# A change to a kernel

A Trainium2 kernel in raw Bass. Each change is traced through the code before it is run; then its result is given, and at the end why.

## The inputs

From the reference program:

~~~python
kernel_name = 'mk_flamingo_gated_d1_seqx_r8_8a0301'
~~~

The reference program's inputs, by name, type and shape:

~~~text
x: float32 [128, 64, 128]
ctx_1024: float32 [128, 64, 128]
g_xattn: float32 [1]
g_ffn: float32 [1]
L0_xattn_W_q: float32 [128, 128]
L0_xattn_b_q: float32 [128]
L0_xattn_W_k: float32 [128, 128]
L0_xattn_b_k: float32 [128]
L0_xattn_W_v: float32 [128, 128]
L0_xattn_b_v: float32 [128]
L0_xattn_W_o: float32 [128, 128]
L0_xattn_b_o: float32 [128]
L0_ffn_w_red: float32 [128, 16]
L0_ffn_wg: float32 [8, 16]
L0_ffn_W1: float32 [8, 128, 256]
L0_ffn_b1: float32 [8, 256]
L0_ffn_W2: float32 [8, 256, 128]
L0_ffn_b2: float32 [8, 128]
~~~

## The kernel

This version passes the check below. Parts that the changes do not touch are left out, as marked.

~~~python
from contextlib import ExitStack
import concourse.bass as bass
from concourse import mybir
ALU = mybir.AluOpType
ACT = mybir.ActivationFunctionType
F32 = mybir.dt.float32
BF16 = mybir.dt.bfloat16
U32 = mybir.dt.uint32
I32 = mybir.dt.int32
AX_X = mybir.AxisListType.X
P = 128
D = 128
H = 16
DK = D // H
S = 64
B = 128
N = B * S
CU = 4
CT = CU * P
NC = N // CT
NU = N // P
# ... lines 22 to 24 left out
ISC = float(DK) ** -0.5
NE = 8
# ... lines 27 to 30 left out
RW = D + 16
DX = D + NE
R_RSTD, R_MEAN, R_GATE, R_ID = DX, DX + 1, DX + 2, DX + 3
# ... lines 34 to 50 stand in the diff
    return peak_slot(g) + (0 if late(g) else 1)
def count_slot(g):
    return GROUPS[g][1] + (13 if late(g) else 17)
def gated_block(nc, x, ctx_in, g_xattn, g_ffn, W_q, b_q, W_k, b_k, W_v, b_v, W_o, b_o, w_red, wg, W1, b1, W2, b2, out):
    es = ExitStack()
    with es:
        def sb(name, shape, dt=F32):
            return es.enter_context(nc.sbuf_tensor(name, shape, dt))
        def pb(name, shape, dt=F32):
            return es.enter_context(nc.psum_tensor(name, shape, dt))
        def sem(name):
            return es.enter_context(nc.semaphore(name))
# ... lines 63 to 66 left out
        b2_parts = nc.dram_tensor("b2_parts", [3, NE * D], BF16, kind="Internal").ap()
        ident = sb("ident", [P, P])
# ... lines 69 to 75 stand in the diff
        gx, tg, gf, tgf = (sb(n, [P, 1]) for n in ("gx", "tg", "gf", "tgf"))
        wo4 = sb("wo4", [P, 2, 2, DX])
# ... lines 78 to 101 left out
        XR = sb("XR", [P, NU, RW])
# ... lines 103 to 119 left out
        V = [sb(f"V{i}", [P, CU, H, 32]) for i in range(3)]
# ... lines 121 to 126 left out
        rank, ebase = sb("rank", [P, NE]), sb("ebase", [P, NE])
        base = [sb(f"base{i}", [P, NE]) for i in range(len(GROUPS))]
# ... lines 129 to 131 left out
        ex, ey, ky = (sb(n, [P, gn, NE]) for n in ("ex", "ey", "ky"))
# ... lines 133 to 140 left out
        ti = sb("ti", [P, 2, NE], I32)
# ... lines 142 to 151 left out
        m0, m1, m2 = (pb(n, [P, 512]) for n in ("m0", "m1", "m2"))
        x_in = [sem(f"x_in{i}") for i in range(3)]
        c_in = [sem(f"c_in{i}") for i in range(2)]
# ... lines 155 to 161 stand in the diff
            sem(n) for n in ("nrm_ok", "wgn_ok", "wred_ps", "wgn_ps", "wgT_ok", "wc_ps", "wc_ok"))
        bhl_ok = sem("bhl_ok")
        chain = sem("chain")
        st_ok, mv_ok, ve_ok, rstd_ok, xn_ok, xb_ok = (
            sem(n) for n in ("st_ok", "mv_ok", "ve_ok", "rstd_ok", "xn_ok", "xb_ok"))
        xT_ps, cT_ps, xT_sb, cT_sb = (sem(n) for n in ("xT_ps", "cT_ps", "xT_sb", "cT_sb"))
        q_ps, k_ps, v_ps = (sem(n) for n in ("q_ps", "k_ps", "v_ps"))
        qb_ok, qf_ok, kb_ok, kT_ok, v_ok = (sem(n) for n in ("qb_ok", "qf_ok", "kb_ok", "kT_ok", "v_ok"))
        kd_in = [sem(f"kd_in{i}") for i in range(2)]
        qd_in = [sem(f"qd_in{i}") for i in range(3)]
        md_ok = sem("md_ok")
        imask_ok, swap_ok, swap_ps, wo4_ok = (sem(n) for n in ("imask_ok", "swap_ok", "swap_ps", "wo4_ok"))
        s1_ps, mx_ok, mT_ps, mS_ok, s2_ps, pt_ok = (sem(n) for n in ("s1_ps", "mx_ok", "mT_ps", "mS_ok", "s2_ps", "pt_ok"))
        pv_ps, rec_ok, ot_ok, x1_ok = (sem(n) for n in ("pv_ps", "rec_ok", "ot_ok", "x1_ok"))
        gst_ok, gmv_ok, g_stat, g_rstd, g_pay, xw_ps, xwT_ok, xwt_ps, lgx_ok = (
            sem(n) for n in ("gst_ok", "gmv_ok", "g_stat", "g_rstd", "g_pay", "xw_ps", "xwT_ok", "xwt_ps", "lgx_ok"))
        wt_ps, wt_ok, woc_ps, woc_ok, woc_sw, wox_ok, std_ok, peak_ok = (
# ... lines 179 to 185 stand in the diff
        f_xn, f_tr, f_xT, f_h, f_g, f_gtr, f_gT, f_o, f_out = (
            sem(n) for n in ("f_xn", "f_tr", "f_xT", "f_h", "f_g", "f_gtr", "f_gT", "f_o", "f_out"))
# ... lines 188 to 191 left out
            return slice(32 * t, 32 * t + 32), slice(S * b, S * b + S)
        def tokens(n, b):
# ... lines 194 to 209 stand in the diff
            return range(i, min(i + 4, T1 if i < T1 else NT))
        block = es.enter_context(nc.Block())
        @block.sync
        def _(sp):
            def load_x(c):
                sp.dma_start(XC[c % 3][:, :, :], x_t[:, CU * c:CU * c + CU]).then_inc(x_in[c % 3], 16)
            def load_c(c):
                sp.dma_start(C[c % 2][:, :, :], c_t[:, CU * c:CU * c + CU]).then_inc(c_in[c % 2], 16)
# ... lines 218 to 223 stand in the diff
            sp.dma_start(wgs[:, :], wg).then_inc(w_in, 16)
            load_c(1)
            load_x(2)
            sp.dma_start(bw[:, :], b2.rearrange("e (a b) -> (e a) b", b=8)).then_inc(we_in, 16)
            def weights(s):
                for e in range(2 * s - 2, 2 * s):
                    if 1 <= s < 5:
                        sp.dma_start(w1[:, e], W1[e]).then_inc(w1_in, 16)
                        sp.dma_start(w1l[:, e], W1[e, D - 1:D, :].to_broadcast([P, HID])).then_inc(w1_in, 16)
# ... lines 233 to 275 left out
            def record(i):
# ... lines 277 to 279 left out
                if first_of_four(i):
                    row_of.update(zip(four(i), nc.values_load_multi_w_load_instructions(
                        row[0:1, four(i).start:four(i).stop], (mybir.EngineType.SP,), min_val=0, max_val=NE * ROWS,
# ... lines 283 to 289 stand in the diff
                if i == NB:
                    sp.wait_ge(bpos_ok, 1)
                if (i - NB) % 2 == 0 and 0 <= e < NE:
                    r = sp.value_load(bpos[0:1, e:e + 1], min_val=0, max_val=NE * ROWS)
# ... lines 294 to 300 stand in the diff
            for q in range(NB):
# ... lines 302 to 308 stand in the diff
            nc.gpsimd.affine_select(out=ident[:, :], in_=ident[:, :], compare_op=ALU.not_equal, fill=1.0, base=0,
                                    pattern=[[-1, P]], channel_multiplier=1).then_inc(ident_ok, 1)
# ... lines 311 to 317 left out
            def with_bias(c):
                nc.gpsimd.tensor_tensor(X[:, CU * c:CU * c + CU, :], XC[c % 3][:, :, :],
                                        tgbo[:, :].rearrange("p (o d) -> p o d", o=1).to_broadcast([P, CU, D]),
# ... lines 321 to 329 left out
            def gate_norm(c):
# ... lines 331 to 333 left out
                nc.gpsimd.tensor_copy(XR[:, CU * c:CU * c + CU, R_MEAN], gmv[:, :, 0])
                nc.gpsimd.tensor_copy(XR[:, CU * c:CU * c + CU, R_RSTD], grstd[:, :]).then_inc(g_pay, 1)
            def fold_bias(half):
                pool.wait_ge(w1_in, 16 * 2 * NE)
                r = slice(NE // 2 * half, NE // 2 * half + NE // 2)
                nc.gpsimd.tensor_tensor(w1[:, r, :], w1[:, r, :], w1l[:, r, :], ALU.subtract).then_inc(w1_ok, 1)
            def send(first, last):
                for u in range(first, last):
                    for g in range(len(GROUPS)):
                        if u == GROUPS[g][0]:
# ... lines 344 to 360 stand in the diff
                nc.gpsimd.memset(blank[:, :], 0.0)
                nc.gpsimd.memset(XR[:, :, R_ID + 1:RW], 0.0)
                nc.gpsimd.memset(b2s[:, :, :].bitcast(U32), 0)
                nc.gpsimd.memset(pick[:, :].bitcast(U32), 0)
                for e in range(NE):
                    nc.gpsimd.memset(rank[:, e:e + 1], float(NE - e))
                    nc.gpsimd.memset(ebase[:, e:e + 1], float(ROWS * e))
                nc.gpsimd.iota(tile_i[:, :], pattern=[[1, T1]], base=0, channel_multiplier=0)
                nc.gpsimd.iota(pos[:, :].bitcast(I32), pattern=[[P, NU]], base=0, channel_multiplier=1).then_inc(pstep, 1)
                pool.wait_ge(pstep, 2)
                nc.gpsimd.affine_select(out=tri[:, :], in_=tri[:, :], compare_op=ALU.is_gt, fill=0.0, base=0,
# ... lines 372 to 374 left out
                nc.gpsimd.tensor_copy(XR[:, :, R_ID].bitcast(I32), pos[:, :].bitcast(I32))
                nc.gpsimd.memset(blank[:, R_ID:R_ID + 1].bitcast(I32), N).then_inc(const_ok, 1)
                pool.wait_ge(const_ok, 1)
                pool.dma_start(records[NE * ROWS:NE * ROWS + P, :], blank[:, :]).then_inc(fill_out, 16)
            def spread(c):
# ... lines 380 to 384 left out
                nc.gpsimd.tensor_tensor(MD[c % 2][:, :, :],
                                        mS[c % 2][:, :].rearrange("p (o t) -> p o t", o=1).to_broadcast([P, HI, P]),
                                        imask[:, :].rearrange("p (i o) -> p i o", o=1).to_broadcast([P, HI, P]),
                                        ALU.mult).then_inc(md_ok, 1)
            sent = 0
            for s in range(NC + 4):
                if 2 <= s < NC + 2:
                    spread(s - 2)
                before, behind = sends.get(s, (0, 0))
                if before:
                    send(sent, sent + before)
                if s == 1:
# ... lines 397 to 411 stand in the diff
                    in_=fo[q][:, :], in_offset=None, bounds_check=N - 1, oob_is_err=False).then_inc(scat[q], 16)
        @block.scalar
        def _(act):
            act.dma_start(wk[:, :], W_k).then_inc(qk_in, 16)
# ... lines 416 to 425 stand in the diff
                                     w[:, :].rearrange("p (t i d) -> p t d i", t=RT, d=DK), ACT.Copy).then_inc(perm_ok, 1)
            for i in range(2):
# ... lines 428 to 437 stand in the diff
                    act.wait_ge(v_ps, s)
                nc.scalar.activation(cT[:, :], m1[:, :], ACT.Copy).then_inc(cT_sb, 1)
            def keys(s):
                act.wait_ge(k_ps, s + 1)
# ... lines 442 to 447 stand in the diff
            for k in range(SLOTS):
                s, j = k // CU, k % CU
                n = k - LAG2
                if 0 <= n < NU:
                    act.wait_ge(s2_ps, n + 1)
                    act.wait_ge(mx_ok, min(k - LAG1 + 1, NU))
                    if n >= 2:
                        act.wait_ge(pv_ps, pv_turn(n - 2 + LAGV))
                    nc.scalar.activation(PT[n % 2][:, :, :].rearrange("p (t i) q -> p t (i q)", t=RT), sc[:, :, 256:512],
# ... lines 457 to 462 stand in the diff
                    if s >= 2:
# ... lines 464 to 469 stand in the diff
                if j == 0 and 1 <= s < NC:
# ... lines 471 to 476 stand in the diff
                        act.wait_ge(s1_ps, CU * (s - 1))
                    nc.scalar.activation(qb[s % 2][:, :], m0[:, :], ACT.Identity, bias=b16[:, 0:1], scale=ISC).then_inc(qb_ok, 1)
                    if s >= 1:
                        act.wait_ge(qd_in[(s - 1) % 3], 16 * HI * ((s - 1) // 3 + 1))
                    nc.scalar.activation(Qf[:, :], m0[:, :], ACT.Identity, bias=b16[:, 0:1], scale=ISC).then_inc(qf_ok, 1)
                if j == 3 and s < NC:
                    act.wait_ge(v_ps, s + 1)
                    if s < 3:
                        act.wait_ge(zero_p, s + 1)
                    else:
                        act.wait_ge(pv_ps, pv_turn(CU * (s - 3) + CU - 1 + LAGV))
                    for b in range(2):
                        r = slice(S * b, S * b + S)
                        i = nc.scalar.activation(V[s % 3][r, :, :, DK * b:DK * b + DK].rearrange("p u h d -> p (u h) d"),
                                                 m1[r, :].rearrange("p (a d) -> p a d", d=DK), ACT.Copy)
                    i.then_inc(v_ok, 1)
                if j == 0 and 2 <= s < NC + 2:
# ... lines 494 to 496 left out
                    nc.scalar.activation(mS[s % 2][:, :], m2[:, 0:P], ACT.Copy, scale=-1.0).then_inc(mS_ok, 1)
                if j == 3 and 1 <= s < NC + 1:
                    act.wait_ge(xw_ps, s)
                    if s >= 2:
# ... lines 501 to 510 stand in the diff
                    if k >= 2:
                        act.wait_ge(f_h, k - 1)
                    nc.scalar.activation(fxT[k % 2][:, :], sc[:, k % 2, 0:P], ACT.Copy).then_inc(f_xT, 1)
                if k >= 1:
                    i = k - 1
                    act.wait_ge(f_h, i + 1)
# ... lines 517 to 522 stand in the diff
            def link(i):
                vc[0] += 1
                i.then_inc(chain, 1)
                dve.wait_ge(chain, vc[0])
            link(nc.vector.memset(kz[:, :], 0.0))
            nc.vector.memset(kz[0:S, 16:16 + DK], 1.0)
            nc.vector.memset(kz[S:P, 16 + DK:32], 1.0).then_inc(kz_ok, 1)
# ... lines 530 to 566 left out
            dve.wait_ge(w_in, 16 * NWI)
            nc.vector.tensor_copy(bvb[:, :], bvc[:, 0:1].to_broadcast([P, D])).then_inc(bvb_ok, 1)
# ... lines 569 to 587 left out
            def make_wo():
                iv = ident[:, :].rearrange("p (a x d) -> p a x d", x=2, d=DK)
                sv = swap[:, :].rearrange("p (a x d) -> p a x d", x=2, d=DK)
                nc.vector.tensor_copy(sv[:, :, 0, :], iv[:, :, 1, :])
                nc.vector.tensor_copy(sv[:, :, 1, :], iv[:, :, 0, :]).then_inc(swap_ok, 1)
                for b in range(2):
                    i = nc.vector.tensor_reduce(bmask[:, b:b + 1], iv[:, :, b, :], mybir.AxisListType.XY, ALU.add)
                link(i)
                for b in range(2):
                    nc.vector.tensor_scalar(wo4[:, b, b, 0:D], wo[:, :], bmask[:, b:b + 1], None, ALU.mult)
            def make_wo_end():
                dve.wait_ge(swap_ps, 1)
                for b in range(2):
                    i = nc.vector.tensor_scalar(wo4[:, b, 1 - b, 0:D], pv[:, 0:D], bmask[:, b:b + 1], None, ALU.mult)
                i.then_inc(wo4_ok, 1)
# ... lines 603 to 607 left out
            def reduced_weights():
                dve.wait_ge(wred_ps, 1)
                link(nc.vector.tensor_copy(wredT[:, :], m2[0:GD, 0:P]))
                link(nc.vector.tensor_reduce(wmean[:, 0:1], wredT[:, :], AX_X, ALU.add))
                link(nc.vector.tensor_scalar_mul(wmean[:, 1:2], wmean[:, 0:1], 1.0 / D))
                nc.vector.tensor_scalar(wredT[:, :], wredT[:, :], wmean[:, 1:2], None, ALU.subtract).then_inc(wgT_ok, 1)
                dve.wait_ge(wgn_ps, 1)
                nc.vector.tensor_copy(wgT[:, :], m2[0:GD, P:P + NE]).then_inc(wgT_ok, 1)
            def gate_weights_end():
                dve.wait_ge(wc_ps, 1)
                nc.vector.tensor_copy(wc[:, 0:NE], m2[:, 0:NE]).then_inc(wc_ok, 1)
# ... lines 619 to 639 left out
            def split_biases():
                dve.wait_ge(we_in, 16)
                link(nc.vector.tensor_copy(bhl[:, 0, :], bw[:, :]))
                link(nc.vector.tensor_tensor(br[:, 0, :], bw[:, :], bhl[:, 0, :], ALU.subtract))
                link(nc.vector.tensor_copy(bhl[:, 1, :], br[:, 0, :]))
                link(nc.vector.tensor_tensor(br[:, 1, :], br[:, 0, :], bhl[:, 1, :], ALU.subtract))
                nc.vector.tensor_copy(bhl[:, 2, :], br[:, 1, :]).then_inc(bhl_ok, 1)
            def gate_stat(c):
                dve.wait_ge(x1_ok, CU * c + CU)
                for u in range(CU):
                    i = nc.vector.bn_stats(gst[:, u, :], X[:, CU * c + u, :])
                i.then_inc(gst_ok, 1)
            def gate_stat_sum(c):
                dve.wait_ge(gst_ok, c + 1)
                if c >= 1:
                    dve.wait_ge(g_pay, c)
                for u in range(CU):
                    i = nc.vector.bn_aggr(gmv[:, u, :], gst[:, u, :])
                i.then_inc(gmv_ok, 1)
                dve.wait_ge(gmv_ok, c + 1)
                nc.vector.tensor_scalar_add(gve[:, :], gmv[:, :, 1], EPS).then_inc(g_stat, 1)
# ... lines 661 to 664 left out
            def route_peak(g):
                f, l = GROUPS[g]
                m = l - f
                e_, c_ = ex[:, 0:m, :], col[:, :, 0:m]
                dve.wait_ge(x1_ok, l)
                link(nc.vector.tensor_tensor(e_, XR[:, f:l, D:DX], per_expert(clog[:, :], m), ALU.add))
                link(nc.vector.tensor_reduce(c_[:, 0], e_, AX_X, ALU.max))
                nc.vector.tensor_tensor(e_, e_, wide(c_[:, 0], m), ALU.subtract).then_inc(peak_ok, 1)
            def route_pick(g):
                f, l = GROUPS[g]
                m = l - f
                e_, k_, c_ = ex[:, 0:m, :], ky[:, 0:m, :], col[:, :, 0:m]
                dve.wait_ge(peak_ok, g + 1)
                link(nc.vector.tensor_single_scalar(k_, e_, 0.0, ALU.is_equal))
                link(nc.vector.tensor_tensor(k_, k_, per_expert(rank[:, :], m), ALU.mult))
                link(nc.vector.tensor_reduce(c_[:, 1], k_, AX_X, ALU.max))
                nc.vector.tensor_tensor(oh[:, f:l, :], k_, wide(c_[:, 1], m), ALU.is_equal).then_inc(oh_ok, 1)
            def route_count(g, counts):
                dve.wait_ge(cnt_ps, g + 1)
                m = GROUPS[g][1] - GROUPS[g][0]
                nc.vector.tensor_copy(cnt[:, 0:m + 1, :].rearrange("p u e -> p (u e)"), counts[:, 0:(m + 1) * NE]).then_inc(cnt_rd, 1)
            def route_place(g):
                f, l = GROUPS[g]
                m = l - f
                k_, c_ = ky[:, 0:m, :], col[:, :, 0:m]
                start = base[g - 1] if g else ebase
                dve.wait_ge(cnt_rd, g + 1)
                nc.vector.tensor_tensor(base[g][:, :], cnt[:, m, :], start[:, :], ALU.add)
                link(nc.vector.tensor_tensor(k_, cnt[:, 0:m, :], per_expert(start[:, :], m), ALU.add))
                link(nc.vector.tensor_tensor(k_, k_, oh[:, f:l, :], ALU.mult))
                link(nc.vector.tensor_reduce(c_[:, 2], k_, AX_X, ALU.add))
                nc.vector.tensor_copy(pos[:, f:l], c_[:, 2]).then_inc(pos_ok, 1)
            def route_scale(g):
                f, l = GROUPS[g]
                m = l - f
                e_ = ex[:, 0:m, :]
                dve.wait_ge(g_pay, l // CU)
                nc.vector.tensor_tensor(e_, e_, XR[:, f:l, R_RSTD:R_RSTD + 1].to_broadcast([P, m, NE]), ALU.mult).then_inc(diff_ok, 1)
            def route_gate(g):
                f, l = GROUPS[g]
                m = l - f
                c_ = col[:, :, 0:m]
                dve.wait_ge(ex_ok, g + 1)
                link(nc.vector.tensor_reduce(c_[:, 3], ey[:, 0:m, :], AX_X, ALU.add))
                link(nc.vector.reciprocal(c_[:, 4], c_[:, 3]))
                nc.vector.tensor_scalar(XR[:, f:l, R_GATE], c_[:, 4], tgf[:, 0:1], None, ALU.mult).then_inc(gate_ok, 1)
# ... lines 711 to 720 left out
            def tile_experts(first, count, ends):
                cm = cmpt[:, 0:count, :]
                link(nc.vector.tensor_tensor(cm, ends.rearrange("p (o e) -> p o e", o=1).to_broadcast([P, count, NE]),
                                             tile_no[:, 0:count].rearrange("p (t o) -> p t o", o=1).to_broadcast([P, count, NE]),
                                             ALU.is_le))
                link(nc.vector.tensor_reduce(rsum[:, 0:count], cm, AX_X, ALU.add))
                nc.vector.tensor_scalar_min(eid[:, first:first + count], rsum[:, 0:count], float(NE - 1)).then_inc(eid_ok, 1)
            def tile_rows(first, count, jumps, shift):
                cm = cmpt[:, 0:count, :]
                link(nc.vector.tensor_tensor(cm, cm, jumps.rearrange("p (o e) -> p o e", o=1).to_broadcast([P, count, NE]),
                                             ALU.mult))
                link(nc.vector.tensor_scalar(rowf[:, 0:count], tile_no[:, 0:count], float(P), shift, ALU.mult, ALU.add))
                dve.wait_ge(eid_ok, 1 if first == 0 else 2)
                link(nc.vector.tensor_reduce(rsum[:, 0:count], cm, AX_X, ALU.add))
                link(nc.vector.tensor_tensor(rowf[:, 0:count], rowf[:, 0:count], rsum[:, 0:count], ALU.add))
                nc.vector.tensor_scalar_min(row[:, first:first + count], rowf[:, 0:count], float(NE * ROWS)).then_inc(row_ok, 1)
# ... lines 737 to 743 stand in the diff
                    running(1, 2)
                if part == 2:
                    nc.vector.memset(edge[:, 0:1], 0.0)
                    link(nc.vector.tensor_scalar_min(edge[:, 1:NE + 1], tl[:, 2, :], float(T1)))
                    link(nc.vector.tensor_scalar(tl[:, 4, :], tl[:, 0, :], float(-P), float(ROWS), ALU.mult, ALU.add))
                    link(nc.vector.tensor_tensor(tl[:, 5, :], edge[:, 1:NE + 1], edge[:, 0:NE], ALU.subtract))
                if part == 3:
                    tile_experts(0, T1, tl[:, 2, :])
                if part == 4:
                    tile_rows(0, T1, tl[:, 4, :], 0.0)
            def rest_tiles(part):
                if part == 0:
                    link(nc.vector.tensor_tensor(ti[:, 0, :], base[LAST][:, :], ebase[:, :], ALU.subtract))
                    nc.vector.tensor_copy(bpos[:, :], base[LAST][:, :]).then_inc(bpos_ok, 1)
                    link(nc.vector.tensor_single_scalar(ti[:, 0, :], ti[:, 0, :], P - 1, ALU.add))
                if part == 1:
                    whole(ti[:, 0, :], 6)
                    link(nc.vector.tensor_tensor(tl[:, 6, :], tl[:, 6, :], tl[:, 5, :], ALU.subtract))
                if part == 2:
                    link(nc.vector.tensor_copy(tl[:, 7, :], tl[:, 6, :]))
                    link(nc.vector.tensor_tensor(tl[:, 9, 0:NE - 1], tl[:, 5, 1:NE], tl[:, 5, 0:NE - 1], ALU.subtract))
                    link(nc.vector.tensor_tensor(tl[:, 9, 0:NE - 1], tl[:, 9, 0:NE - 1], tl[:, 6, 0:NE - 1], ALU.subtract))
                if part == 3:
                    running(7, 8)
                if part == 4:
                    nc.vector.memset(tl[:, 9, NE - 1:NE], float(NE * ROWS))
                    link(nc.vector.tensor_scalar(tl[:, 9, 0:NE - 1], tl[:, 9, 0:NE - 1], float(P), float(ROWS), ALU.mult, ALU.add))
                    link(nc.vector.tensor_scalar(tl[:, 4, 0:1], tl[:, 5, 0:1], float(P), None, ALU.mult))
                if part == 5:
                    tile_experts(T1, T2, tl[:, 8, :])
                if part == 6:
                    tile_rows(T1, T2, tl[:, 9, :], tl[:, 4, 0:1])
# ... lines 776 to 781 stand in the diff
                    x_logits(s - 2)
                if 0 <= n < NU:
# ... lines 784 to 791 left out
                if 0 <= n < NU:
                    dve.wait_ge(pv_ps, pv_turn(k))
                    nc.vector.reciprocal(rec[:, :], pv[:, P:2 * P]).then_inc(rec_ok, 1)
                n = k - LAGO
# ... lines 796 to 802 left out
                if 0 <= n < NU:
                    dve.wait_ge(rec_ok, n + 1)
                    nc.vector.tensor_tensor(OT[n % 2][:, :], pv[:, 0:P], rec[:, :], ALU.mult).then_inc(ot_ok, 1)
                if j == 0 and 2 <= s + 1 < NC:
                    stat(s + 1)
                if j == 1 and 2 <= s + 1 < NC:
                    stat_sum(s + 1)
                for c in gate_st.get(k, ()):
                    gate_stat(c)
                for c in gate_mv.get(k, ()):
                    gate_stat_sum(c)
                if k == 1:
# ... lines 815 to 836 stand in the diff
                    route_pick(pick_at[k])
                if k - 1 in count_at:
                    route_place(count_at[k - 1])
# ... lines 840 to 847 stand in the diff
                if i >= 2:
                    dve.wait_ge(f_tr, i - 1)
                nc.vector.tensor_scalar(fx[p][:, 0:D - 1], rr[q][:, 0:D - 1], rr[q][:, R_MEAN:R_MEAN + 1], rr[q][:, R_RSTD:R_RSTD + 1],
                                        ALU.subtract, ALU.mult).then_inc(f_xn, 1)
# ... lines 852 to 857 left out
            def f_end(i):
# ... lines 859 to 861 left out
                    dve.wait_ge(scat[q], 16 * (i // NB))
                nc.vector.scalar_tensor_tensor(out=fo[q][:, :], in0=(m0, m1)[i % 2][:, 0:D], scalar=rr[q][:, R_GATE:R_GATE + 1],
                                               in1=rr[q][:, 0:D], op0=ALU.mult, op1=ALU.add).then_inc(f_out, 1)
            f_norm(0)
# ... lines 866 to 877 stand in the diff
        def _(pe):
            def setup_attention():
                pe.wait_ge(brow_ok, 1)
                pe.wait_ge(pstep, 1)
                for g in range(2):
                    i = nc.tensor.matmul(m2[:, g:g + 1], browp[0:1, g, :], one[0:1, 0:1], start=True, stop=True)
                i.then_inc(bcol_ps, 1)
            def setup_out():
                pe.wait_ge(bvb_ok, 1)
                pe.wait_ge(b16_ok, 1)
                nc.tensor.matmul(m2[:, 128:128 + D], bvb[:, :], wo[:, :], start=True, stop=True).then_inc(bvo_ps, 1)
            def setup_wo():
                pe.wait_ge(swap_ok, 1)
                nc.tensor.matmul(pv[:, 0:D], swap[:, :], wo[:, :], start=True, stop=True).then_inc(swap_ps, 1)
            def setup_gate():
                pe.wait_ge(w_in, 16 * NWI)
                pe.wait_ge(tgbo_ok, 1)
                nc.tensor.transpose(m2[0:GD, 0:P], wred[:, :], ident[:, :]).then_inc(wred_ps, 1)
                pe.wait_ge(wgn_ok, 1)
                nc.tensor.transpose(m2[0:GD, P:P + NE], wgn[:, :], ident[0:NE, 0:NE]).then_inc(wgn_ps, 1)
# ... lines 898 to 912 left out
            def setup_gate_end():
                pe.wait_ge(wgT_ok, 2)
                nc.tensor.matmul(m2[:, 0:NE], wredT[:, :], wgT[:, :], start=True, stop=True).then_inc(wc_ps, 1)
# ... lines 916 to 948 left out
            def scores(k):
                n = k - LAG2
                if 0 <= n < NU:
# ... lines 952 to 961 left out
                    pe.wait_ge(mx_ok, min(k - LAG1, NU))
                    scores2(n)
            def count(g, o):
                f, l = GROUPS[g]
                m = l - f
                pe.wait_ge(oh_ok, g + 1)
                nc.tensor.matmul(o[:, 0:m * NE], tri[:, :], oh[:, f:l, :].rearrange("p u e -> p (u e)"), start=True, stop=False,
                                 skip_group_check=True)
                for u in range(m):
                    i = nc.tensor.matmul(o[:, (u + 1) * NE:(m + 1) * NE].rearrange("p (w e) -> p w e", e=NE), ones[:, :],
                                         oh[:, f + u:f + u + 1, :].to_broadcast([P, m - u, NE]), start=False, stop=(u == m - 1),
                                         skip_group_check=True)
                i.then_inc(cnt_ps, 1)
# ... lines 975 to 982 stand in the diff
                    pe.wait_ge(ot_ok, min(no + 1, NU))
                last = None
                if 0 <= n < NU:
# ... lines 986 to 989 left out
                    vf = V[c % 3][:, :, :, :].rearrange("p u h r -> p (u h r)")
# ... lines 991 to 1012 left out
            def x_logits(c):
# ... lines 1014 to 1017 left out
                for u in range(CU):
                    i = nc.tensor.matmul(m2[32 * u:32 * u + 32, P:2 * P], wc[:, :], xT[c % 2][:, P * u:P * u + P],
# ... lines 1020 to 1027 left out
            for k in range(SLOTS):
                s, j = k // CU, k % CU
                scores(k)
                peaks(k)
# ... lines 1032 to 1039 stand in the diff
                        pe.wait_ge(v_ok, s)
                    for u in range(CU):
# ... lines 1042 to 1047 stand in the diff
                        pe.wait_ge(qf_ok, s)
                    for u in range(CU):
                        i = nc.tensor.transpose(m0[:, P * u:P * u + P], xn[:, u, :], ident[:, :])
                    i.then_inc(xT_ps, 1)
                if j == 0 and 2 <= s < NC + 2:
                    pe.wait_ge(xwT_ok, s - 1)
                    nc.tensor.transpose(m2[:, 2 * P:3 * P], xwT[:, :], ident[:, :]).then_inc(xwt_ps, 1)
                    pe.wait_ge(mx_ok, CU * (s - 1))
                    nc.tensor.transpose(m2[:, 0:P], mx[s % 2][:, :, :].rearrange("p t r -> p (t r)"),
                                        ident[:, :]).then_inc(mT_ps, 1)
                if j == 1 and 1 <= s < NC:
                    keys(s)
                if j == 2 and s < NC:
                    pe.wait_ge(xT_sb, s + 1)
                    if k - 1 in count_at:
                        pe.wait_ge(cnt_rd, count_at[k - 1] + 1)
                    nc.tensor.matmul(m0[:, :], wqp[:, :], xT[s % 2][:, :], start=True, stop=True).then_inc(q_ps, 1)
                if j == 3 and s < NC:
                    pe.wait_ge(kb_ok, s + 1)
                    pe.wait_ge(kT_ok, s + 1)
                    for u in range(CU):
                        i = nc.tensor.matmul(m1[:, D * u:D * u + D], cT[:, P * u:P * u + P], wv[:, :], start=True, stop=True,
                                             skip_group_check=True)
# ... lines 1071 to 1086 stand in the diff
                    pe.wait_ge(qf_ok, min(s, NC))
                    count(count_at[k], m0)
# ... lines 1089 to 1095 left out
            def f_expert(k):
                e_of[k] = nc.values_load(eid[0:1, k:k + 1], (mybir.EngineType.PE,), min_val=0, max_val=NE - 1,
                                         skip_runtime_bounds_check_because="a count of experts, cut at the last one")
# ... lines 1099 to 1121 left out
            for k in range(NT + 3):
                if k == T1:
# ... lines 1124 to 1127 left out
                    f_hidden(k - 1)
                if k < NT:
# ... lines 1130 to 1135 stand in the diff
        "L0_xattn_W_v", "L0_xattn_b_v", "L0_xattn_W_o", "L0_xattn_b_o", "L0_ffn_w_red", "L0_ffn_wg",
        "L0_ffn_W1", "L0_ffn_b1", "L0_ffn_W2", "L0_ffn_b2"]
# ... lines 1138 to 1152 left out
~~~

## The check

Each version is built for the chip and then run in the instruction-level simulator with its race detector on. The run must end, and the outputs must be finite and agree with the reference within bounds. A version can fail by a data race, a semaphore race, a deadlock, NaN or inf, wrong values, a read of memory that it has not written, or a refusal by the build. The simulator fills memory that was never written with NaN and refuses most reads of bytes that still belong to an earlier tile.

## Change 1, to the kernel above

~~~diff
--- before.py
+++ after.py
@@ -34,17 +34,18 @@
 ROWS = N + P
 NB = 16
 LAG1, LAG2, LAGV, LAGO = 4, 10, 11, 12
-GROUPS = [(0, 16), (16, 32), (32, 44), (44, 52), (52, 64)]
-T1 = (GROUPS[-1][0] * P - NE * (P - 1)) // P
+GROUPS = [(0, 16), (16, 32), (32, 44), (44, 52), (52, 60), (60, 64)]
+LAST, LISTED = len(GROUPS) - 1, len(GROUPS) - 3
+EARLY = GROUPS[LISTED][1]
+T1 = (EARLY * P - NE * (P - 1)) // P
 T2 = NT - T1
-SLOTS = NU + LAGO + 3
+SLOTS = NU + LAGO
 def x1_slot(c):
     return CU * c + CU - 1 + LAGO
 def gate_slots(c):
-    first = x1_slot(c) + 1
-    return (first, first) if c == NC - 1 else (first, first + 1)
+    return x1_slot(c) + 1, x1_slot(c) + 2
 def late(g):
-    return GROUPS[g][1] + 17 >= NU
+    return GROUPS[g][1] + 20 >= NU
 def peak_slot(g):
     return GROUPS[g][1] + (12 if late(g) else 14)
 def pick_slot(g):
@@ -69,7 +70,7 @@
         wq, wk, wv, wo = (sb(n, [P, D]) for n in ("wq", "wk", "wv", "wo"))
         wqp, wkp = sb("wqp", [P, D]), sb("wkp", [P, D])
         brow, browp = sb("brow", [1, 2, D]), sb("browp", [1, 2, D])
-        one = sb("one", [1, 1])
+        one, warm = sb("one", [1, 1]), sb("warm", [1, 1])
         b16 = sb("b16", [P, 2])
         bvc, bvb = sb("bvc", [P, 1]), sb("bvb", [P, D])
         bo, tgbo = sb("bo", [P, D]), sb("tgbo", [P, D])
@@ -155,7 +156,7 @@
         qk_in, w_in = sem("qk_in"), sem("w_in")
         we_in, bp_out, bs_in, w1_in, w1_ok = (sem(n) for n in ("we_in", "bp_out", "bs_in", "w1_in", "w1_ok"))
         ident_ok, const_ok, zero_v, zero_p = sem("ident_ok"), sem("const_ok"), sem("zero_v"), sem("zero_p")
-        pstep = sem("pstep")
+        pstep, one_ok = sem("pstep"), sem("one_ok")
         kz_ok, perm_ok, brow_ok, bvb_ok, sel_ok = (sem(n) for n in ("kz_ok", "perm_ok", "brow_ok", "bvb_ok", "sel_ok"))
         bcol_ps, b16_ok, tg_ok, bvo_ps, tgbo_ok = (sem(n) for n in ("bcol_ps", "b16_ok", "tg_ok", "bvo_ps", "tgbo_ok"))
         nrm_ok, wgn_ok, wred_ps, wgn_ps, wgT_ok, wc_ps, wc_ok = (
@@ -179,7 +180,7 @@
             sem(n) for n in ("wt_ps", "wt_ok", "woc_ps", "woc_ok", "woc_sw", "wox_ok", "std_ok", "peak_ok"))
         diff_ok, ex_ok, oh_ok, cnt_ps, cnt_rd, pos_ok, gate_ok = (
             sem(n) for n in ("diff_ok", "ex_ok", "oh_ok", "cnt_ps", "cnt_rd", "pos_ok", "gate_ok"))
-        rec_out, fill_out, blank_out = sem("rec_out"), sem("fill_out"), sem("blank_out")
+        rec_out, rec_late, fill_out, blank_out = (sem(n) for n in ("rec_out", "rec_late", "fill_out", "blank_out"))
         eid_ok, row_ok, bpos_ok = sem("eid_ok"), sem("row_ok"), sem("bpos_ok")
         r_in = [sem(f"r_in{i}") for i in range(NB)]
         scat = [sem(f"scat{i}") for i in range(NB)]
@@ -194,16 +195,16 @@
             u = n % CU
             return slice(P * u + S * b, P * u + S * b + S)
         gate_st, gate_mv = {}, {}
-        for c in range(NC):
+        for c in range(NC - 1):
             a, m = gate_slots(c)
             gate_st.setdefault(a, []).append(c)
             gate_mv.setdefault(m, []).append(c)
-        peak_at = {peak_slot(g): g for g in range(len(GROUPS))}
-        pick_at = {pick_slot(g): g for g in range(len(GROUPS))}
-        count_at = {count_slot(g): g for g in range(len(GROUPS))}
-        sends = {9: (0, 4), 10: (3, 3), 11: (3, 3), 13: (0, 4), 14: (3, 3), 15: (2, 4), 16: (6, 6), 17: (4, 4)}
+        peak_at = {peak_slot(g): g for g in range(LAST)}
+        pick_at = {pick_slot(g): g for g in range(LAST)}
+        count_at = {count_slot(g): g for g in range(LAST)}
+        sends = {9: (0, 4), 10: (3, 3), 11: (3, 3), 13: (0, 4), 14: (3, 3), 15: (6, 4), 16: (4, 4), 17: (4, 4), 18: (0, 3), 19: (0, 5)}
         f_bank = (pv, m2)
-        LAST = len(GROUPS) - 1
+        last_count = m0[:, 2 * P:2 * P + (GROUPS[LAST][1] - GROUPS[LAST][0] + 1) * NE]
         def first_of_four(i):
             return (i if i < T1 else i - T1) % 4 == 0
         def four(i):
@@ -218,6 +219,10 @@
             load_x(0)
             load_c(0)
             load_x(1)
+            sp.dma_start(wv[:, :], W_v).then_inc(w_in, 16)
+            sp.dma_start(wo[:, :], W_o).then_inc(w_in, 16)
+            sp.dma_start(gx[:, :], g_xattn.rearrange("(o n) -> o n", o=1).to_broadcast([P, 1])).then_inc(w_in, 16)
+            sp.dma_start(gf[:, :], g_ffn.rearrange("(o n) -> o n", o=1).to_broadcast([P, 1])).then_inc(w_in, 16)
             sp.dma_start(bvc[:, :], b_v.rearrange("(n o) -> n o", o=1)).then_inc(w_in, 16)
             sp.dma_start(bo[:, :], b_o.rearrange("(o n) -> o n", o=1).to_broadcast([P, D])).then_inc(w_in, 16)
             sp.dma_start(wred[:, :], w_red).then_inc(w_in, 16)
@@ -283,7 +288,7 @@
                         skip_runtime_bounds_check_because="a count of rows, cut at the blank block's first")[1]))
                 sp.dma_start(rr[q][:, :], records[bass.ds(row_of.pop(i), P), :]).then_inc(r_in[q], 16)
             sp.wait_ge(row_ok, 1)
-            sp.wait_ge(rec_out, 16 * GROUPS[LAST][0])
+            sp.wait_ge(rec_out, 16 * EARLY)
             for i in range(T1):
                 record(i)
                 e = (i - NB) // 2
@@ -294,7 +299,7 @@
                     sp.dma_start(records[bass.ds(r, P), :], blank[:, :]).then_inc(blank_out, 16)
             sp.wait_ge(fill_out, 16)
             sp.wait_ge(blank_out, 16 * NE)
-            sp.wait_ge(rec_out, 16 * NU)
+            sp.wait_ge(rec_late, 16 * (NU - EARLY))
             sp.wait_ge(row_ok, 2)
             for i in range(T1, NT):
                 record(i)
@@ -302,7 +307,7 @@
                 sp.wait_ge(scat[q], 16 * ((NT - 1 - q) // NB + 1))
         @block.gpsimd
         def _(pool):
-            nc.gpsimd.memset(one[:, :], 1.0)
+            nc.gpsimd.memset(one[:, :], 1.0).then_inc(one_ok, 1)
             nc.gpsimd.memset(mhalf[:, :], -0.5)
             nc.gpsimd.memset(ident[:, :], 0.0).then_inc(pstep, 1)
             pool.wait_ge(pstep, 1)
@@ -344,17 +349,16 @@
                             pool.wait_ge(pos_ok, g + 1)
                             pool.wait_ge(gate_ok, g + 1)
                     nc.gpsimd.indirect_dma_start(out=records, out_offset=bass.IndirectOffsetOnAxis(ap=pos[:, u:u + 1], axis=0),
-                                                 in_=XR[:, u, :], in_offset=None).then_inc(rec_out, 16)
+                                                 in_=XR[:, u, :], in_offset=None).then_inc(rec_out if u < EARLY else rec_late, 16)
             nc.gpsimd.memset(V[0][:, :, :, :], 0.0).then_inc(zero_p, 1)
+            nc.gpsimd.memset(V[1][:, :, :, :], 0.0).then_inc(zero_p, 1)
             deviation(0)
-            nc.gpsimd.memset(V[1][:, :, :, :], 0.0).then_inc(zero_p, 1)
             deviation(1)
             pool.wait_ge(nrm_ok, 1)
             nc.gpsimd.tensor_tensor(nrm[:, 1:2], nrm[:, 0:1], nrm[:, 3:4], ALU.pow).then_inc(nrm_ok, 1)
             pool.wait_ge(tgbo_ok, 1)
             with_bias(0)
             with_bias(1)
-            nc.gpsimd.memset(V[2][:, :, :, :], 0.0).then_inc(zero_p, 1)
             def constants():
                 nc.gpsimd.memset(tri[:, :], 1.0)
                 nc.gpsimd.memset(ones[:, :], 1.0)
@@ -397,15 +401,18 @@
                     constants()
                 if 2 <= s + 1 < NC:
                     norm(s + 1)
+                if s == 1:
+                    nc.gpsimd.memset(V[2][:, :, :, :], 0.0).then_inc(zero_p, 1)
                 if s >= 4:
                     gate_norm(s - 4)
                 if 6 <= s < 8:
                     fold_bias(s - 6)
                 send(sent + before, sent + before + behind)
                 sent += before + behind
-            send(*GROUPS[LAST])
             for i in range(NT):
                 q = i % NB
+                if i == 6:
+                    send(*GROUPS[LAST])
                 pool.wait_ge(f_out, i + 1)
                 nc.gpsimd.indirect_dma_start(
                     out=out_rows, out_offset=bass.IndirectOffsetOnAxis(ap=rr[q][:, R_ID:R_ID + 1].bitcast(U32), axis=0),
@@ -416,10 +423,8 @@
             act.dma_start(wq[:, :], W_q).then_inc(qk_in, 16)
             for i, b_ in enumerate((b_q, b_k)):
                 act.dma_start(brow[:, i, :], b_.rearrange("(o n) -> o n", o=1)).then_inc(qk_in, 16)
-            act.dma_start(wv[:, :], W_v).then_inc(w_in, 16)
-            act.dma_start(wo[:, :], W_o).then_inc(w_in, 16)
-            act.dma_start(gx[:, :], g_xattn.rearrange("(o n) -> o n", o=1).to_broadcast([P, 1])).then_inc(w_in, 16)
-            act.dma_start(gf[:, :], g_ffn.rearrange("(o n) -> o n", o=1).to_broadcast([P, 1])).then_inc(w_in, 16)
+            act.wait_ge(one_ok, 1)
+            nc.scalar.activation(warm[:, :], one[:, :], ACT.Copy)
             act.wait_ge(qk_in, 16 * NQK)
             for w, wp in ((wk, wkp), (wq, wqp)):
                 nc.scalar.activation(wp[:, :].rearrange("p (t d i) -> p t d i", t=RT, d=DK),
@@ -428,10 +433,15 @@
                 b_ = nc.scalar.activation(browp[:, i, :].rearrange("o (t d i) -> o t d i", t=RT, d=DK),
                                           brow[:, i, :].rearrange("o (t i d) -> o t d i", t=RT, d=DK), ACT.Copy)
             b_.then_inc(brow_ok, 1)
-            act.wait_ge(bcol_ps, 1)
-            nc.scalar.mul(b16[:, 0:1], m2[:, 0:1], ISC)
-            nc.scalar.activation(b16[:, 1:2], m2[:, 1:2], ACT.Copy).then_inc(b16_ok, 1)
-            act.wait_ge(b16_ok, 1)
+            def bias_columns():
+                act.wait_ge(bcol_ps, 1)
+                nc.scalar.mul(b16[:, 0:1], m2[:, 0:1], ISC)
+                nc.scalar.activation(b16[:, 1:2], m2[:, 1:2], ACT.Copy).then_inc(b16_ok, 1)
+                act.wait_ge(b16_ok, 1)
+            def gate_exp(g):
+                m = GROUPS[g][1] - GROUPS[g][0]
+                act.wait_ge(diff_ok, g + 1)
+                nc.scalar.activation(ey[:, 0:m, :], ex[:, 0:m, :], ACT.Exp).then_inc(ex_ok, 1)
             def turned_context(s):
                 act.wait_ge(cT_ps, s + 1)
                 if s >= 1:
@@ -442,6 +452,7 @@
                 if s >= 1:
                     act.wait_ge(kd_in[(s - 1) % 2], 16 * HI * ((s - 1) // 2 + 1))
                 nc.scalar.activation(kb[:, :], m1[:, :], ACT.Identity, bias=b16[:, 1:2]).then_inc(kb_ok, 1)
+            def keys_turned(s):
                 if s >= 3:
                     act.wait_ge(s2_ps, CU * (s - 2))
                 nc.scalar.activation(kT[s % 3][:, :], m1[:, :], ACT.Identity, bias=b16[:, 1:2]).then_inc(kT_ok, 1)
@@ -457,6 +468,7 @@
                                          ACT.Exp).then_inc(pt_ok, 1)
                 if k == 0:
                     turned_context(0)
+                    bias_columns()
                     keys(0)
                 if j == 0 and s < NC:
                     act.wait_ge(xT_ps, s + 1)
@@ -464,6 +476,7 @@
                         act.wait_ge(xw_ps, s - 1)
                     nc.scalar.activation(xT[s % 2][:, :], m0[:, :], ACT.Copy).then_inc(xT_sb, 1)
                 if k == 0:
+                    keys_turned(0)
                     act.wait_ge(w_in, 16 * NWI)
                     nc.scalar.activation(tg[:, :], gx[:, :], ACT.Tanh)
                     nc.scalar.activation(tgf[:, :], gf[:, :], ACT.Tanh).then_inc(tg_ok, 1)
@@ -471,6 +484,7 @@
                     turned_context(s)
                 if j == 1 and 1 <= s < NC:
                     keys(s)
+                    keys_turned(s)
                 if j == 2 and s < NC:
                     act.wait_ge(q_ps, s + 1)
                     if s >= 2:
@@ -501,10 +515,7 @@
                         act.wait_ge(xwt_ps, s - 1)
                     nc.scalar.activation(xwT[:, :], m2[:, P:2 * P], ACT.Copy).then_inc(xwT_ok, 1)
                 if k - 1 in count_at:
-                    g = count_at[k - 1]
-                    m = GROUPS[g][1] - GROUPS[g][0]
-                    act.wait_ge(diff_ok, g + 1)
-                    nc.scalar.activation(ey[:, 0:m, :], ex[:, 0:m, :], ACT.Exp).then_inc(ex_ok, 1)
+                    gate_exp(count_at[k - 1])
             for k in range(NT + 1):
                 if k < NT:
                     act.wait_ge(f_tr, k + 1)
@@ -517,6 +528,8 @@
                     if i >= 2:
                         act.wait_ge(f_gtr, i - 1)
                     nc.scalar.activation(fg[i % 2][:, :], sc[:, 2 + i % 2, 0:HID], ACT.Gelu).then_inc(f_g, 1)
+                if k == 6:
+                    gate_exp(LAST)
         @block.vector
         def _(dve):
             vc = [0]
@@ -737,7 +750,7 @@
             def whole_tiles(part):
                 if part == 0:
                     dve.wait_ge(const_ok, 1)
-                    link(nc.vector.tensor_tensor(ti[:, 0, :], base[LAST - 1][:, :], ebase[:, :], ALU.subtract))
+                    link(nc.vector.tensor_tensor(ti[:, 0, :], base[LISTED][:, :], ebase[:, :], ALU.subtract))
                     whole(ti[:, 0, :], 0)
                 if part == 1:
                     link(nc.vector.tensor_copy(tl[:, 1, :], tl[:, 0, :]))
@@ -776,6 +789,8 @@
             for k in range(SLOTS):
                 s, j = k // CU, k % CU
                 n = k - LAG1
+                if k == 7:
+                    gate_weights_end()
                 if k - 1 in count_at:
                     route_count(count_at[k - 1], m0)
                 if j == 1 and 2 <= s < NC + 2:
@@ -815,22 +830,21 @@
                     make_masks()
                 if k == 2:
                     bias_row()
-                    make_wo()
-                if k == 3:
+                if k == 5:
                     gate_weights()
-                if k == 4:
-                    make_wo_end()
-                if k == 5:
-                    reduced_weights()
                     nc.vector.memset(Qd[2][:, :, :], 0.0).then_inc(zero_v, 1)
                 if k == 6:
+                    reduced_weights()
+                    make_wo()
+                if k == 7:
+                    make_wo_end()
+                if k == 8:
                     turned_weights()
-                    gate_weights_end()
-                if k == 8:
+                if k == 9:
                     output_logits()
-                if k == 9:
+                    split_biases()
+                if k == 10:
                     output_logits_end()
-                    split_biases()
                 if k in peak_at:
                     route_peak(peak_at[k])
                 if k in pick_at:
@@ -840,8 +854,14 @@
                     route_scale(count_at[k - 1])
                 if k - 2 in count_at:
                     route_gate(count_at[k - 2])
-                if 0 <= k - 3 - count_slot(LAST - 1) < 5:
-                    whole_tiles(k - 3 - count_slot(LAST - 1))
+                if k == count_slot(LISTED) + 2:
+                    whole_tiles(0)
+                    whole_tiles(1)
+                if k == count_slot(LISTED) + 3:
+                    whole_tiles(2)
+                    whole_tiles(3)
+                if k == count_slot(LISTED) + 4:
+                    whole_tiles(4)
             def f_norm(i):
                 q, p = i % NB, i % 2
                 dve.wait_ge(r_in[q], 16 * (i // NB) + 16)
@@ -866,12 +886,24 @@
             for k in range(NT + 3):
                 if k + 1 < NT:
                     f_norm(k + 1)
-                if k == 0:
-                    route_gate(LAST)
                 if 2 <= k < NT + 2:
                     f_turn(k - 2)
-                if 0 <= k - 1 < 7:
-                    rest_tiles(k - 1)
+                if k == 0:
+                    gate_stat(NC - 1)
+                if k == 1:
+                    gate_stat_sum(NC - 1)
+                    route_peak(LAST)
+                if k == 2:
+                    route_pick(LAST)
+                if k == 5:
+                    route_count(LAST, last_count)
+                    route_place(LAST)
+                if k == 6:
+                    route_scale(LAST)
+                if k == 8:
+                    route_gate(LAST)
+                if 0 <= k - 9 < 7:
+                    rest_tiles(k - 9)
                 if k >= 3:
                     f_end(k - 3)
         @block.tensor
@@ -975,8 +1007,8 @@
             def values(k):
                 n, no = k - LAGV, k - LAGO
                 if k == LAGV:
+                    pe.wait_ge(kz_ok, 1)
                     pe.wait_ge(wox_ok, 1)
-                    pe.wait_ge(kz_ok, 1)
                 if no >= 1:
                     pe.wait_ge(x1_ok, min(no, NU))
                 if no >= 0:
@@ -1032,8 +1064,6 @@
                 values(k)
                 if j == 3 and 1 <= s < NC + 1:
                     x_logits(s - 1)
-                if k == 0:
-                    setup_attention()
                 if j == 0 and s < NC:
                     pe.wait_ge(c_in[s % 2], 16 * (s // 2 + 1))
                     if s >= 1:
@@ -1042,6 +1072,7 @@
                         i = nc.tensor.transpose(m1[:, P * u:P * u + P], C[s % 2][:, u, :], ident[:, :])
                     i.then_inc(cT_ps, 1)
                     if s == 0:
+                        setup_attention()
                         keys(0)
                     pe.wait_ge(xn_ok, s + 1)
                     if s >= 1:
@@ -1071,16 +1102,16 @@
                     i.then_inc(v_ps, 1)
                 if k == 2:
                     setup_out()
-                if k == 3:
+                if k == 5:
+                    setup_gate()
+                if k == 6:
+                    setup_gate_end()
                     setup_wo()
-                if k == 4:
-                    setup_gate()
-                if k == 5:
+                if k == 7:
                     setup_turn()
-                    setup_gate_end()
-                if k == 7:
+                if k == 8:
                     setup_logits()
-                if k == 8:
+                if k == 9:
                     setup_logits_end()
                 if k in count_at:
                     pe.wait_ge(xT_sb, min(s + 1, NC))
@@ -1130,6 +1161,8 @@
                     f_expert(k)
                 if 2 <= k <= NT + 1:
                     f_turn(k - 2)
+                if k == 4:
+                    count(LAST, last_count)
                 if k >= 3:
                     f_back(k - 3)
 _INS = ["x", "ctx_1024", "g_xattn", "g_ffn", "L0_xattn_W_q", "L0_xattn_b_q", "L0_xattn_W_k", "L0_xattn_b_k",
~~~

### Trace

1. The diff in order.
   - Constants: six groups with (52,60),(60,64); LAST=5, LISTED=3, EARLY=52; SLOTS 79→76; `gate_slots` and `late` altered.
   - SBUF `warm`; semaphores `one_ok` and `rec_late`.
   - `gate_st`/`gate_mv` drop chunk 15; `peak_at`, `pick_at`, `count_at` drop LAST; `sends` redrawn; `last_count` = m0 columns 256:296.
   - SP: four loads into `w_in`; waits on `rec_out` and `rec_late`.
   - Pool: V[1] and V[2] memsets moved; `send(*GROUPS[LAST])` at i=6.
   - ACT: warm activation, `bias_columns`, `keys_turned`, `gate_exp` at k=6.
   - DVE: setup steps moved; tile listing merged; the last group's routing goes into the FFN loop.
   - PE: setup steps moved; `count(LAST, last_count)` at k=4.

2. Group arithmetic. EARLY=52, so T1=(6656−1016)//128=44, the old value. `late` means an end ≥44, so of the groups left in `count_at` 2, 3, 4. Count slots are 33, 49, 57, 65, 73 and late peaks 56, 64, 72. Unit 43 reaches x1 in slot 43+12=55, so `route_peak(2)` in 56 has its `x1_ok` 44. Group 4: unit 59 in slot 71, peak 72.

3. Does SLOTS=76 cut off work? Unit 63 has x1 in slot 75, the last. Group 4's place is 74 and its gate 75, both in range. Gone is PE's trip at k=76 with `pe.wait_ge(x1_ok, min(no, NU))` at 64. The FFN's pv write needs the tile chain that begins with `f_norm(0)`'s `f_xn`, which DVE issues after its slot-75 work; that chain stands in for the wait.

4. Sends. The totals run 4,10,16,20,26,36,44,52,55,60, and the Pool loop ends at s=19, so units 60..63 remain for i=6. Group 2 begins behind `gate_norm(11)` at s=15, and its gate is in slot 59. Group 4 begins at s=18 after `gate_norm(14)`.

5. Can Pool and DVE wait in a circle? `route_scale(4)` in slot 74 wants `g_pay` 15, from `gate_norm(14)` at s=18, fed by statistics in slots 72 and 73. Pool's earlier wait at s=17 is `gate_ok` 4, reached in slot 67. `route_scale(2)` in 58 wants 11, from s=14, fed by slots 56 and 57; the same s=14 holds `norm(15)`, fed by `stat_sum(15)` in slot 57. `route_scale(3)` in 66 wants 13, from s=16, fed by 64 and 65. No circle.

6. The late group. DVE k=0 runs `gate_stat(15)`, k=1 its sum and the peak, k=2 the pick, k=5 count and place, k=6 scale, k=8 gate. Pool reaches `gate_norm(15)` at s=19 without any FFN output. PE counts at k=4 after `oh_ok` 6, raised in DVE k=2. ACT's exponential at k=6 waits for `diff_ok` 6 from DVE k=6. DVE k=8 waits for `ex_ok` 6. Pool at i=6 waits for `gate_ok` 6, while DVE `f_end` looks at `scat` only from tile 16. Nothing here closes a loop.

7. SP at i=16 waits for `bpos_ok`, raised in DVE k=9 by `rest_tiles(0)`. DVE there has needed `f_norm(10)`, hence records 0..10, issued before that wait. `rest_tiles` ends at k=15, well before tile 44 needs `row_ok` 2.

8. Semaphore totals. `rec_out` receives exactly 52×16=832 and SP waits for 832; `rec_late` receives 12×16=192 and SP waits for 192. The Trainium skill's DMA page warns that a count shared by DMAs in flight can pass early through a later DMA's part increments. Here each wait is for the whole total, so no later DMA can fill it. The split is needed, since nothing now holds units 52..59 behind SP's wait.

9. Do SP's first reads meet late record writes? The list comes from `base[LISTED]`, counts through unit 51, and only whole tiles; 44 is their guaranteed minimum. Late records have higher rows within each expert. The blank rows start at `base[LAST]`, above all records. Byte ranges stay apart.

10. Shared tiles. `ex` is rewritten by `route_peak(5)` after DVE waited for `ex_ok` 5 in slot 75. `ey` is rewritten after `diff_ok` 6, and DVE's read for group 4 was in slot 75. `cnt` is rewritten by DVE after linked reads. XR's gate column is written before `gate_ok` and sent after it.

11. `last_count` in m0. m=4, so (4+1)×8=40 columns, 256:296, inside one bank. `f_end` reads m0 0:128. Count's `start=True` clears bits over the whole bank, not data; tile 0's result is complete by PE k=3 and the following `f_back(1)` uses m1, judging by `(m0, m1)[i % 2]`. The inside of `f_back` is left out. Later starts clear bits but leave the count's bytes.

12. Is the bank itself contested? PE's count may run beside DVE `f_end(0)`, since `oh_ok` 6 precedes that read and no printed line adds `f_out`. Likewise `route_count(LAST)` in DVE k=5 may run beside `f_back(2)`. The Trainium skill's PSUM page says two engines in one bank and quadrant at once raise a collision even at disjoint columns. On the chip this is a hazard. Whether the simulator counts it depends on its grain: in printed, unchanged lines PE writes m2 0:P right after raising `xwt_ps` for 2P:3P, and no printed wait holds that write for a reader of 2P:3P. That hints at a byte grain, without proof. It stays open.

13. Setup moves. `one` is written, then `one_ok`, before `warm`; PE's `pstep` wait still covers it. At k=0 PE issues cT, `setup_attention`, `keys(0)`; ACT does `turned_context`, `bias_columns`, `keys`, xT, `keys_turned`. PE's m1 overwrite at k=3 waits for both `kb_ok` and `kT_ok`. No reversal.

14. Gate weights. DVE k=5 gives `wgn_ok`, PE k=5 transposes, DVE k=6 reduces, PE k=6 makes wc and the swap, DVE k=7 first copies wc and later ends wo4. PE `x_logits(0)` at k=7 comes before `setup_turn`, and `gate_weights_end` stands at the top of DVE slot 7, so waiting for wc cannot stall. wgT is read in DVE k=6, ahead of m2's P:2P reuse. `setup_turn` and `setup_logits` have hidden banks; `values` at k=11 waits for `wox_ok`, from DVE k=10.

15. V[2] is zeroed at s=1 and ACT first asks for `zero_p` 3 at s=2, j=3. The `w_in` increments keep their number. `whole_tiles(0)` and `(1)` adjoin in slot 67; `rest_tiles(1)` follows `whole` directly with a dependent read, so that use is consistent. The bodies of `whole` and `running` are not printed. New SBUF is some tens of bytes.

16. Weighing: counts, waits and deadlock paths close. The riskiest access is `last_count` in the bank that `f_end` reads; its bytes are kept apart by columns 256:296, and `cnt_ps` orders the count's own read. Only a bank-grained race check would turn this into B. The forecast is a pass.

Verdict before the run: it passes the check (chance of passing: 70 in 100).

### Result

The version failed with a data race.

~~~text
PsumBankConflict: PSUM bank conflict (core 0): PE WRITE(m0) and the earlier DVE READ(m0) both use PSUM bank 5, partitions 0-31, and nothing orders them: the earlier instruction is DVE instruction #741 and engine PE is only synchronized with DVE instructions through #739.
Prior Instruction I-4478 : DVE TensorScalarPtr wait:S[f_o]>=1 out=[dt.float32@fo0_set:[[128, 128], [1, 128]]] in=[dt.float32@m0_set:[[512, 128], [1, 128]], dt.float32@rr0_set+138:[[144, 128], [1, 1]], dt.float32@rr0_set:[[144, 128], [1, 128]]] op0=AluOpType.mult reverse0=False op1=AluOpType.add reverse1=False apply_transpose=False is_tensor_scalar_addr=False is_scalar_tensor_tensor=True is_tensor_tensor_scan=False negate_second_output=False  update:S[f_out]++1
Current Instruction I-9934 :  PE Matmult wait:S[oh_ok]>=6 out=[dt.float32@m0_set+256:[[512, 128], [1, 32]]] in=[dt.bfloat16@oh_set+480:[[512, 128], [1, 32]], dt.bfloat16@tri_set:[[128, 128], [1, 128]]] start_tensor_calc=True stop_tensor_calc=False tile_size=(128, 128) tile_position=(0, 0) 
~~~

## Trying a fix

Step 12 found both overlaps in m0. Bank 5's DVE READ, #741, is `f_end(0)`; PE is only synchronized with DVE through #739, so `count` needs `f_out` 1. The same slip follows: `f_back(2)` needs `cnt_rd` 6 against `route_count`'s read.

~~~diff
--- before.py
+++ after.py
@@ -1163,5 +1163,8 @@
                     f_turn(k - 2)
                 if k == 4:
+                    pe.wait_ge(f_out, 1)
                     count(LAST, last_count)
+                if k == 5:
+                    pe.wait_ge(cnt_rd, LAST + 1)
                 if k >= 3:
                     f_back(k - 3)
~~~

The first wait puts `f_end(0)` before the count, and the second puts the counts' read before `f_back(2)`. DVE needs only PE's k=3 work for `f_out` 1. For `cnt_rd` 6 it needs `cnt_ps` 6, `f_back(1)` and likely PE's `f_turn(3)`, all issued before the new wait, so no circle shows. The remaining risk is a fault in the moved setup or late routing that the first stop hid. Chance of passing: 80 in 100.

The patched version passed the check.

The run confirms that no race, deadlock or wrong value remains under the check; the patched version was not run on a chip. The patch cures the fault and keeps the late group's routing in the expert loop. It gives up two overlaps: PE's count beside `f_end(0)`, and `f_back(2)` beside `route_count`. Neither wait was tested alone, so the second one's need is not proven by a run. The try guessed at left-out lines for `f_turn(3)`.

## Why change 1 failed

The deciding rule comes from the message: two engines in one PSUM bank and partition quadrant must be ordered, even at disjoint columns.

In the old kernel the last count ran in the attention slots, and DVE issued `route_count` before `f_norm(0)`, so no `f_end` was in flight.

A chip would be harmed if the accesses overlap: the Trainium skill's PSUM page reports `PSUM_COLLISION` and wrong read data for a PE write against a VectorE read.

The trace in hindsight. Step 12 named the exact pair and the second one, and even cited the bank-and-quadrant rule, then left both open. It argued a byte grain from "no printed wait holds that write for a reader of 2P:3P". The body of that m2 reader is left out, so its own waits could order the pair; the absence shows nothing about the checker. Step 16 then turned "It stays open" into a pass, with "its bytes are kept apart by columns 256:296".

Step 11's preserved bytes are a correct point about data, but not about bank access. The printed code already pointed to the race, though parts of PE's expert loop are left out: `oh_ok` comes from k=2, `f_end(k - 3)` starts at k=3, no printed wait on `f_out` precedes `count`, and the output spans all 128 partitions. The recounted group, slot, send and semaphore totals in steps 2 to 9 hold. The patched version carries waits for both pairs.

To carry over. When a matmul moves to a place where another engine reads or writes its PSUM bank, order it against each of that engine's accesses to the same bank and quadrant, earlier and later; disjoint columns do not suffice. Do not infer the checker's grain from a pair whose other side is not printed.
